# A change to a kernel

A Trainium2 kernel in raw Bass. Each change is traced through the code before it is run; then its result is given, and at the end why.

## The kernel

This version passes the check below. Parts that the changes do not touch are left out, as marked.

~~~python
from contextlib import ExitStack
import concourse.bass as bass
from concourse import mybir
P = 128
PER = 8
GE = P * PER
UNROLL = 4
COPIES = 4
HALF = PER // 2
WIN = 64
EPS = 1e-5
SLOPE = 0.2
PIECES = 2
PART = 18
# ... lines 15 to 17 left out
CAP = PART * P
FILLED = 14
TAIL = PART - FILLED
EARLY = 96
# ... lines 22 to 27 stand in the diff
BF16 = mybir.dt.bfloat16
I32 = mybir.dt.int32
AX_X = mybir.AxisListType.X
# ... lines 31 to 44 left out
def at_least(s, n):
    return (not known(s)) or s >= n
# ... lines 47 to 51 left out
def gnn_layer(nc, x, src, dst, edge, Wn, bn, Wq, bq, Wk, bk, Wv, bv, We, be, A1, b1, A2, b2,
              gamma, beta, out):
    N, D = x.shape
    E, DE = edge.shape
    H = A2.shape[1]
    assert D == P and DE == P // 2 and WIN + DE == P
    FULL = E // GE
    LAST = FULL
    NG = FULL + 1
    TAIL0 = E - GE
    AGAIN = FULL * GE - TAIL0
    TR = N // P
    NREM = N - TR * P
    NT = TR + 1
    NPAD = NT * P
    NBK = NT + 1
# ... lines 68 to 70 left out
    ZROWS = -(-(N + P) // P) * P
    CH = -(-NG // P)
    NU = NT * UNITS
# ... lines 74 to 80 stand in the diff
        if known(t) and t == TR and table.shape[0] < NPAD:
            return table[TR * P:N, :]
        top = table.shape[0] // P
        return table[0:top * P, :].rearrange("(t p) f -> p t f", p=P)[:, bass.ds(t, n), :]
    with ExitStack() as ctx:
        def sb(name, shape, dt=F32):
            return ctx.enter_context(nc.sbuf_tensor(name, shape, dt))
        def sem(name):
            return ctx.enter_context(nc.semaphore(name))
        passed = sem("passed")
        eps = sb("eps", [P, 1])
# ... lines 92 to 102 stand in the diff
        no_row = sb("no_row", [P, TAIL, RW])
        tail_mask = sb("tail_mask", [P, PER])
        h_sb = sb("h_sb", [P, NT, D])
        w2 = sb("w2", [P, D])
        win = sb("win", [P, UNROLL, 2, 2 * D])
# ... lines 108 to 115 left out
        cnt = sb("cnt", [P, NBK, PIECES])
# ... lines 117 to 119 left out
        with ExitStack() as st:
            def tmp(name, shape, dt=F32):
                return st.enter_context(nc.sbuf_tensor(name, shape, dt))
            def psum(name, shape):
                return st.enter_context(nc.psum_tensor(name, shape, F32))
# ... lines 125 to 129 left out
            we = tmp("we", [DE, D])
            a1 = tmp("a1", [P, 3, D])
            bcol = tmp("bcol", [P, 3])
            b2_b = tmp("b2_b", [P, H])
# ... lines 134 to 143 stand in the diff
            std = tmp("std", [P, NT])
            rstd = tmp("rstd", [P, NT])
            shift_x = tmp("shift_x", [P, NT])
# ... lines 147 to 158 left out
            made = sem("made")
# ... lines 160 to 166 left out
            ready = sem("ready")
# ... lines 168 to 177 left out
            span_found = sem("span_found")
            stored = [sem("stored0"), sem("stored1")]
# ... lines 180 to 188 stand in the diff
            LOOP_END = 16
            assert NSTEP - LOOP_END >= 2 * CH
# ... lines 191 to 196 left out
            with nc.Block() as block:
                @block.gpsimd
                def _(pool):
                    nc.gpsimd.memset(x_sb[:, TR, :], 0.0).then_inc(made, 1)
                    nc.gpsimd.memset(dgroup[:, CH - 1, :], 0).then_inc(made, 1)
# ... lines 202 to 207 stand in the diff
                    nc.gpsimd.memset(ones_f[:], 1.0).then_inc(made, 1)
                    nc.gpsimd.memset(win[:], 0.0).then_inc(made, 1)
                    nc.gpsimd.memset(ok_i[:], 0).then_inc(made, 1)
                    nc.gpsimd.memset(no_row[:], 0.0).then_inc(made, 1)
# ... lines 212 to 221 stand in the diff
                                            base=-AGAIN, pattern=[[1, PER]], channel_multiplier=PER).then_inc(made, 1)
# ... lines 223 to 229 stand in the diff
                        nc.gpsimd.tensor_tensor(h_sb[:, bass.ds(s * NB + (NB - 1), 1), :].rearrange("p a k -> p (a k)"),
                                                raw[:, u % 2, 0:D], bias[:, 0:D], ALU.add).then_inc(pool_tab_ready, 1)
                        if at_least(s, 2):
                            pool.wait_ge(stored[u % 2], (s - u % 2) * 16)
                        nc.gpsimd.tensor_tensor(tabs[:, u % 2, NB - 1, :], raw[:, u % 2, D:4 * D], bias[:, D:4 * D],
                                                ALU.add).then_inc(pool_tab_ready, 1)
# ... lines 236 to 300 left out
                def _(pe):
# ... lines 302 to 315 left out
                    def turn(s, u):
                        pe.wait_ge(xn_ready, s + 1)
                        if at_least(s, 2):
                            pe.wait_ge(hT_ready, s - 1)
                        for k in range(tiles(s)):
                            last = pe.transpose(ps_t[:, u % 2, k * P:(k + 1) * P], xn[:, u % 2, k, :], ident[:])
                        last.then_inc(turned, 1)
# ... lines 323 to 340 left out
                    for c in range(CH):
                        pe.matmul(ps_w[:, 0, c * P:(c + 1) * P], dmin[:, c:c + 1].to_broadcast([P, P]), ident[:],
                                  start=True, stop=True)
                        last = pe.matmul(ps_w[:, 1, c * P:(c + 1) * P], dspan[:, c:c + 1].to_broadcast([P, P]), ident[:],
# ... lines 345 to 385 left out
                def _(dve):
# ... lines 387 to 414 left out
                    def turned_weights():
# ... lines 416 to 418 left out
                        nc.vector.tensor_copy(weT[:, 0, :], ps_w[:, 0, 2 * P:2 * P + DE]).then_inc(w_copied, 1)
                        nc.vector.tensor_copy(weT[:, 1, :], ps_w[:, 0, 2 * P:2 * P + DE]).then_inc(w_copied, 1)
                    def constants():
                        dve.wait_ge(made, N_MADE)
                        nc.vector.tensor_copy(part[:, 0:2], part_i[:, 0:2]).then_inc(ready, 1)
                        nc.vector.tensor_scalar(part[0:WIN, 2:3], part_i[0:WIN, 0:1], 0.0, None, ALU.add).then_inc(ready, 1)
                        nc.vector.tensor_scalar(part[WIN:P, 2:3], part_i[WIN:P, 0:1], -float(WIN), None, ALU.add).then_inc(ready, 1)
                        nc.vector.tensor_copy(iota_f[:], iota_i[:]).then_inc(ready, 1)
# ... lines 427 to 434 stand in the diff
                        nc.vector.tensor_copy(wm[:, D:2 * D], ps_w[:, 1, 0:D])
                        nc.vector.tensor_copy(wm[:, 3 * D:4 * D], ps_w[:, 1, D:2 * D]).then_inc(ready, 1)
                        nc.vector.tensor_copy(w2[:], ps_w[:, 1, 2 * D:3 * D])
                        for u in range(UNROLL):
                            nc.vector.tensor_copy(win[0:DE, u, 0, D:2 * D], ps_w[0:DE, 1, 2 * D:3 * D])
                            op = nc.vector.tensor_copy(win[WIN:P, u, 1, D:2 * D], ps_w[WIN:P, 1, 2 * D:3 * D])
                        op.then_inc(ready, 1)
                        nc.vector.tensor_copy(bias[:, D:2 * D], ps_w[:, 0, 0:D])
                        nc.vector.tensor_tensor(bias[:, 3 * D:4 * D], bias[:, 3 * D:4 * D], ps_w[:, 0, D:2 * D],
                                                ALU.add).then_inc(ready, 1)
# ... lines 445 to 480 left out
        def in_group(s, n):
            return (not known(s)) or 0 <= s + n < NG
        def one_by_one(lo, hi, step):
            for s in range(lo, hi):
                step(s, s % UNROLL)
        def looped(eng, lo, hi, step):
            assert lo % UNROLL == 0 and (hi - lo) % UNROLL == 0
            with eng.Fori(0, (hi - lo) // UNROLL) as i:
                for k in range(UNROLL):
                    step(i * UNROLL + (lo + k), k)
        LOOPS_END = UNROLL * (LAST // UNROLL)
        def group_steps(eng, step):
            one_by_one(0, UNROLL, step)
            looped(eng, UNROLL, LOOPS_END, step)
            one_by_one(LOOPS_END, NG, step)
        with ExitStack() as st:
            def tmp(name, shape, dt=F32):
                return st.enter_context(nc.sbuf_tensor(name, shape, dt))
            def psum(name, shape):
                return st.enter_context(nc.psum_tensor(name, shape, F32))
            src_all = tmp("src_all", [P, NG, PER], I32)
            dst_all = tmp("dst_all", [P, NG, PER], I32)
            rel_all = tmp("rel_all", [P, NG, HALF, 2], BF16)
            bkt_all = tmp("bkt_all", [P, NG, PER], BF16)
# ... lines 505 to 524 stand in the diff
            edges_in = [sem(f"edges_in{u}") for u in range(UNROLL)]
            win_in = [sem(f"win_in{u}") for u in range(UNROLL)]
            padded = sem("padded")
            iota_there = sem("iota_there")
            index_chain = sem("index_chain")
            edge_turned = sem("edge_turned")
            rel_ready = sem("rel_ready")
            rel_spread = sem("rel_spread")
            feats_ready = sem("feats_ready")
# ... lines 534 to 551 stand in the diff
                    def load_indices(c):
                        g0, g1 = SEG * c, min(SEG * (c + 1), FULL)
                        if c:
                            sp.wait_ge(index_in, 32 * c)
                        for there, here in ((src, src_all), (dst, dst_all)):
                            sp.dma_start(here[:, g0:g1, :], there[g0 * GE:g1 * GE].rearrange("(g p j) -> p g j", p=P, j=PER)
                                         ).then_inc(index_in, 16)
                            if c == NSEG - 1:
                                sp.dma_start(here[:, LAST:LAST + 1, :], there[TAIL0:E].rearrange("(g p j) -> p g j", p=P, j=PER)
                                             ).then_inc(index_in, 16)
# ... lines 562 to 574 stand in the diff
                        row = sp.value_load(base_i[0:1, bass.ds(s, 1)], min_val=0, max_val=N - WIN)
                        sp.dma_start(win[WIN:P, u, 0, :], kv_tab[bass.ds(row, WIN), :]).then_inc(win_in[u], 16)
                        sp.dma_start(win[0:WIN, u, 1, :], kv_tab[bass.ds(row, WIN), :]).then_inc(win_in[u], 16)
# ... lines 578 to 583 stand in the diff
                                empty((s - first) * n + i, h)
                        one_by_one(0, UNROLL, load)
                        looped(sp, 4, 8, load)
# ... lines 587 to 596 left out
                        for c in range(4, NSEG):
                            load_indices(c)
                            looped(sp, SEG * (c - 1) + 8, SEG * c + 8 if c < NSEG - 1 else LOOPS_END, load)
                        one_by_one(LOOPS_END, NG, load)
                @block.gpsimd
                def _(pool):
# ... lines 603 to 612 stand in the diff
                    with pool.If(flag):
                        nc.gpsimd.memset(rows[:], 0.0).then_inc(padded, 1)
# ... lines 615 to 624 stand in the diff
                @block.tensor
# ... lines 626 to 640 stand in the diff
                            for x, (p0, p1) in enumerate(((0, WIN), (WIN, P))):
                                last = pe.matmul(ps_rel[p0:p1, k, :],
# ... lines 643 to 666 stand in the diff
                            pe.wait_ge(onehot_ready, s * 2 + 2)
# ... lines 668 to 712 stand in the diff
                        act.wait_ge(hot_ready, s + 1)
                        if at_least(s, UNROLL):
                            act.wait_ge(rel_spread, s - (UNROLL - 1))
                        nc.scalar.activation(rel[:, u, :, :], rel_all[:, bass.ds(s, 1), :, :].rearrange("p a k x -> p (a k) x"),
# ... lines 717 to 726 stand in the diff
                        nc.scalar.activation(rows[:, u, :, D], src_all[:, bass.ds(s, 1), :].rearrange("p a j -> p (a j)"),
                                             ACT.Copy).then_inc(lo_done, 1)
                        for k in range(HALF):
                            act.wait_ge(row_made, s * HALF + (k + 1))
                            nc.scalar.activation(
# ... lines 732 to 747 stand in the diff
                def _(dve):
                    def indices(c):
                        g0, g1 = SEG * c, min(SEG * (c + 1), NG)
# ... lines 751 to 753 left out
                        base = base_neg[:, g0:g1].rearrange("p (g k) -> p g k", k=1).to_broadcast([P, n, HALF])
# ... lines 755 to 760 left out
                        nc.vector.tensor_copy(bkt_all[:, g0:g1, :], bkt_i[:, 0:n, :]).then_inc(index_chain, 1)
                        dve.wait_ge(index_chain, 2 * c + 2)
                        if c == NSEG - 1:
                            nc.vector.tensor_tensor(bkt_all[:, LAST, :], bkt_all[:, LAST, :], dump[:], ALU.max
                                                    ).then_inc(index_chain, 1)
# ... lines 766 to 798 stand in the diff
                            return
# ... lines 800 to 837 stand in the diff
                        for c in range(1, NSEG):
                            there = SEG * (c - 1) + 32
                            if done < EARLY <= there:
# ... lines 841 to 850 stand in the diff
                            done = there
                        looped(dve, done, LOOPS_END, step)
                        one_by_one(LOOPS_END, NG, step)
                        count_piece(1, NG)
                        dve.wait_ge(ok_chain, 2)
                        nc.vector.tensor_reduce(least[:, 0:1], cnt[:, 0:NT - 1, :], AX_XY, ALU.min).then_inc(ok_chain, 1)
                        nc.vector.tensor_reduce(least[:, 1:2], cnt[:], AX_XY, ALU.max).then_inc(ok_chain, 1)
                        dve.wait_ge(ok_chain, 4)
                        nc.vector.tensor_scalar(least[:, 2:3], least[:, 0:1], float(FILLED * P), None, ALU.is_ge
                                                ).then_inc(ok_chain, 1)
# ... lines 861 to 896 left out
        def ring_count(i, k, size):
            turn = [16 * len(pieces_of(r)) for r in range(k % size, PAIR, size)]
            return i * sum(turn) + sum(turn[:k // size + 1])
        with ExitStack() as st:
            def tmp(name, shape, dt=F32):
                return st.enter_context(nc.sbuf_tensor(name, shape, dt))
            def psum(name, shape):
                return st.enter_context(nc.psum_tensor(name, shape, F32))
# ... lines 905 to 921 left out
            VRING = 9
# ... lines 923 to 933 left out
            with ExitStack() as ps1:
                ps_lo = ps1.enter_context(nc.psum_tensor("ps_lo", [P, 2, UNIT, P], F32))
                ps_z = ps1.enter_context(nc.psum_tensor("ps_z", [P, 2, UNIT, P], F32))
                ps_s = ps1.enter_context(nc.psum_tensor("ps_s", [P, 2, 512], F32))
                ps_y = ps1.enter_context(nc.psum_tensor("ps_y", [P, 2, 512], F32))
# ... lines 939 to 964 left out
        with ExitStack() as st:
            def tmp(name, shape, dt=F32):
                return st.enter_context(nc.sbuf_tensor(name, shape, dt))
            def psum(name, shape):
                return st.enter_context(nc.psum_tensor(name, shape, F32))
# ... lines 970 to 1014 left out
            with ExitStack() as ps2:
                sp_z = ps2.enter_context(nc.psum_tensor("sp_z", [P, 2, PER, P], F32))
                sp_e = ps2.enter_context(nc.psum_tensor("sp_e", [P, HALF, P], F32))
                sp_s = ps2.enter_context(nc.psum_tensor("sp_s", [P, 512], F32))
            with ExitStack() as ps2:
                sp_src = ps2.enter_context(nc.psum_tensor("sp_src", [P, PER, P], F32))
                sp_x = ps2.enter_context(nc.psum_tensor("sp_x", [P, PER, P], F32))
# ... lines 1022 to 1048 left out
        with nc.Block() as block:
# ... lines 1050 to 1132 left out
            def _(pool):
# ... lines 1134 to 1185 left out
                def with_gather():
# ... lines 1187 to 1191 left out
                    nc.gpsimd.affine_select(out=earlier[:], in_=earlier[:], compare_op=ALU.is_gt, fill=0.0,
                                            base=0, pattern=[[-1, P]], channel_multiplier=1).then_inc(sl_made, 1)
# ... lines 1194 to 1205 left out
            def _(pe):
                def spread(i, k):
                    g = i * PAIR + k
                    pe.wait_ge(lo_ready, g + 1)
                    if past(i, k - 2):
                        pe.wait_ge(one_ready, g - 1)
                    for c in range(UNIT):
                        last = pe.matmul(ps_lo[:, k % 2, c, :], lo_b[:, k % 3, c:c + 1].to_broadcast([P, P]), ident_b[:],
                                         start=True, stop=True)
                    last.then_inc(lo_spread, 1)
                def make_z(i, k):
# ... lines 1217 to 1226 left out
                    pe.matmul(ps_z[:, k % 2, :, :].rearrange("p c e -> p (c e)"), q_rows[:, b, :],
                              onehot[:, k % 2, :, :].rearrange("p c e -> p (c e)"), start=False, stop=True,
                              skip_group_check=True).then_inc(z_ready, 1)
                def heads(i, k):
# ... lines 1231 to 1234 left out
                    for c in range(UNIT):
                        j = k % UNITS * UNIT + c
                        last = pe.matmul(ps_s[:, b, j * H:(j + 1) * H], mid[:, k % 2, c, :], a2[:], start=True, stop=True)
# ... lines 1238 to 1245 left out
                def sum_step(i, k):
# ... lines 1247 to 1252 left out
                    for c in range(UNIT):
                        last = pe.matmul(ps_y[:, b, 0:D], spot[:, k % 2, c, :], v_rows[:, k % VRING, c, 0:D],
                                         start=(k % UNITS == 0 and c == 0), stop=(k % UNITS == UNITS - 1 and c == UNIT - 1),
                                         skip_group_check=True)
# ... lines 1257 to 1263 left out
                def turn1(s, u):
# ... lines 1265 to 1267 left out
                    for k in range(HALF):
                        last = pe.transpose(sp_e[:, k, :], sl_edges[:, u, 2 * k:2 * k + 2, :].rearrange("p j f -> p (j f)"), ident[:])
# ... lines 1270 to 1441 left out
                def one_hot(i, k):
                    g = i * PAIR + k
                    dve.wait_ge(lo_spread, g + 1)
                    if past(i, k - 2):
                        dve.wait_ge(z_ready, g - 1)
                    nc.vector.tensor_scalar(onehot[:, k % 2, :, :], ps_lo[:, k % 2, :, :], part[:, 0:1], None, ALU.is_equal
                                            ).then_inc(one_ready, 1)
# ... lines 1449 to 1486 left out
                def place(i, k):
                    g = i * PAIR + k
                    dve.wait_ge(v_in[k % VRING], ring_count(i, k, VRING))
                    if past(i, k - 2):
                        dve.wait_ge(y_part, g - 1)
                    for c in range(UNIT):
                        op = nc.vector.tensor_scalar(spot[:, k % 2, c, :], iota_f[:], v_rows[:, k % VRING, c, D:D + 1],
                                                     weight[:, bass.ds(g * UNIT + c, 1)], ALU.is_equal, ALU.mult)
                    op.then_inc(spot_ready, 1)
# ... lines 1496 to 1647 left out
~~~

## The check

Each version is built for the chip and then run in the instruction-level simulator with its race detector on. The run must end, and the outputs must be finite and agree with the reference within bounds. A version can fail by a data race, a semaphore race, a deadlock, NaN or inf, wrong values, a read of memory that it has not written, or a refusal by the build. The simulator fills memory that was never written with NaN and refuses most reads of bytes that still belong to an earlier tile.

## Change 1, to the kernel above

~~~diff
--- before.py
+++ after.py
@@ -22,6 +22,7 @@
 PAIR = 2 * UNITS
 RING = 6
 SEG = 64
+AHEAD = 2
 ALU = mybir.AluOpType
 ACT = mybir.ActivationFunctionType
 F32 = mybir.dt.float32
@@ -74,7 +75,7 @@
     assert E % GE and N % P and NT % 2 == 0 and PAIR % RING == 0
     q_tab = nc.dram_tensor("q_tab", [NPAD, D], F32).ap()
     kv_tab = nc.dram_tensor("kv_tab", [NPAD, 2 * D], F32).ap()
-    CUT = UNROLL * (NG // (PIECES * UNROLL)) + 1
+    CUT = UNROLL * (NG // (PIECES * UNROLL)) + AHEAD
     slots_tab = [nc.dram_tensor(f"slots{h}", [ROWS, RW], F32).ap() for h in range(PIECES)]
     acc = [nc.dram_tensor(f"acc{r}", [ZROWS, D], F32).ap() for r in range(COPIES)]
     def nodes_of(table, t, n):
@@ -92,11 +93,11 @@
         ident = sb("ident", [P, P])
         ident_b = sb("ident_b", [P, P], BF16)
         before_b = sb("before_b", [P, P], BF16)
-        after_b = sb("after_b", [P, P], BF16)
+        lower = sb("lower", [P, PER, PER])
         ones_b = sb("ones_b", [P, P], BF16)
         ones_f = sb("ones_f", [1, P])
         iota_f = sb("iota_f", [P, P])
-        start_f = sb("start_f", [P, HALF, NBK])
+        start_f = sb("start_f", [P, NBK])
         slot_of = sb("slot_of", [P, PART])
         part = sb("part", [P, 3])
         dump = sb("dump", [P, PER])
@@ -134,10 +135,10 @@
             wqT = tmp("wqT", [P, D])
             wkT = tmp("wkT", [P, D])
             weT = tmp("weT", [P, 2, DE])
-            tri_f = tmp("tri_f", [P, 2, P])
+            tri_f = tmp("tri_f", [P, P])
             part_i = tmp("part_i", [P, 3], I32)
             iota_i = tmp("iota_i", [P, P], I32)
-            start_i = tmp("start_i", [P, HALF, NBK], I32)
+            start_i = tmp("start_i", [P, NBK], I32)
             slot_of_i = tmp("slot_of_i", [P, PART], I32)
             stats = tmp("stats", [P, UNROLL, NB, 6])
             mv = tmp("mv", [P, UNROLL, NB, 2])
@@ -180,9 +181,9 @@
             last_emptied = sem("last_emptied")
             span_chain = sem("span_chain")
             span_turned = sem("span_turned")
-            N_FILLED = 12
+            N_FILLED = 13
             N_MADE = N_FILLED + 10
-            N_READY = 13
+            N_READY = 12
             ON_DVE = NB - 1
             LOADS = 16
             FIRST_LOADS = 7
@@ -202,6 +203,7 @@
                     nc.gpsimd.memset(eps[:], EPS).then_inc(made, 1)
                     nc.gpsimd.memset(ident[:], 0.0).then_inc(made, 1)
                     nc.gpsimd.memset(tri_f[:], 1.0).then_inc(made, 1)
+                    nc.gpsimd.memset(lower[:], 1.0).then_inc(made, 1)
                     nc.gpsimd.memset(tail_mask[:], 1.0).then_inc(made, 1)
                     nc.gpsimd.memset(dump[:], 0.0).then_inc(made, 1)
                     nc.gpsimd.memset(ones_b[:], 1.0).then_inc(made, 1)
@@ -212,10 +214,10 @@
                     pool.wait_ge(made, N_FILLED)
                     nc.gpsimd.affine_select(out=ident[:], in_=ident[:], compare_op=ALU.not_equal, fill=1.0,
                                             base=0, pattern=[[-1, P]], channel_multiplier=1).then_inc(made, 1)
-                    nc.gpsimd.affine_select(out=tri_f[:, 0, :], in_=tri_f[:, 0, :], compare_op=ALU.is_gt, fill=0.0,
+                    nc.gpsimd.affine_select(out=tri_f[:], in_=tri_f[:], compare_op=ALU.is_gt, fill=0.0,
                                             base=0, pattern=[[1, P]], channel_multiplier=-1).then_inc(made, 1)
-                    nc.gpsimd.affine_select(out=tri_f[:, 1, :], in_=tri_f[:, 1, :], compare_op=ALU.is_ge, fill=0.0,
-                                            base=0, pattern=[[-1, P]], channel_multiplier=1).then_inc(made, 1)
+                    nc.gpsimd.affine_select(out=lower[:], in_=lower[:], compare_op=ALU.is_gt, fill=0.0,
+                                            base=0, pattern=[[1, PER], [-1, PER]], channel_multiplier=0).then_inc(made, 1)
                     nc.gpsimd.affine_select(out=tail_mask[:], in_=tail_mask[:], compare_op=ALU.is_ge, fill=0.0,
                                             base=-AGAIN, pattern=[[1, PER]], channel_multiplier=PER).then_inc(made, 1)
                     nc.gpsimd.affine_select(out=dump[:], in_=dump[:], compare_op=ALU.is_ge, fill=float(NT),
@@ -223,7 +225,7 @@
                     nc.gpsimd.iota(part_i[:, 0:1], [[0, 1]], base=0, channel_multiplier=1).then_inc(made, 1)
                     nc.gpsimd.iota(part_i[:, 1:2], [[0, 1]], base=N, channel_multiplier=1).then_inc(made, 1)
                     nc.gpsimd.iota(iota_i[:], [[1, P]], base=0, channel_multiplier=0).then_inc(made, 1)
-                    nc.gpsimd.iota(start_i[:], [[0, HALF], [CAP, NBK]], base=0, channel_multiplier=0).then_inc(made, 1)
+                    nc.gpsimd.iota(start_i[:], [[CAP, NBK]], base=0, channel_multiplier=0).then_inc(made, 1)
                     nc.gpsimd.iota(slot_of_i[:], [[P, PART]], base=0, channel_multiplier=1).then_inc(made, 1)
                     def add_bias(s, u):
                         pool.wait_ge(raw_ready, s + 1)
@@ -427,8 +429,7 @@
                         nc.vector.tensor_copy(start_f[:], start_i[:]).then_inc(ready, 1)
                         nc.vector.tensor_copy(slot_of[:], slot_of_i[:]).then_inc(ready, 1)
                         nc.vector.tensor_copy(ident_b[:], ident[:]).then_inc(ready, 1)
-                        nc.vector.tensor_copy(before_b[:], tri_f[:, 0, :]).then_inc(ready, 1)
-                        nc.vector.tensor_copy(after_b[:], tri_f[:, 1, :]).then_inc(ready, 1)
+                        nc.vector.tensor_copy(before_b[:], tri_f[:]).then_inc(ready, 1)
                     def weights_of():
                         dve.wait_ge(w_made, 1)
                         dve.wait_ge(more_in, 16 * (LOADS - FIRST_LOADS))
@@ -505,20 +506,22 @@
             bkt_i = tmp("bkt_i", [P, SEG, PER], I32)
             rel = tmp("rel", [P, UNROLL, HALF, 2], BF16)
             edges = tmp("edges", [P, UNROLL, PER, DE])
-            even = tmp("even", [P, 2, HALF, P])
-            odd = tmp("odd", [P, 2, HALF, P])
-            hot = tmp("hot", [P, 2, PER, NBK], BF16)
-            held = tmp("held", [P, 2, HALF, NBK])
+            even = tmp("even", [P, UNROLL, HALF, P])
+            odd = tmp("odd", [P, UNROLL, HALF, P])
+            hot = tmp("hot", [P, UNROLL, PER, NBK], BF16)
+            held = tmp("held", [P, PER, NBK + PER])
+            alike = tmp("alike", [P, PER, PER])
+            base = tmp("base", [P, NBK])
+            full = tmp("full", [P, NBK])
             slot_f = tmp("slot_f", [P, UNROLL, PER])
             slot_i = tmp("slot_i", [P, UNROLL, PER], I32)
             rows = tmp("rows", [P, UNROLL, PER, RW])
             limit = tmp("limit", [P, PER])
             least = tmp("least", [P, 4])
-            ps_e = psum("ps_e", [P, HALF, P])
+            ps_e = psum("ps_e", [P, 2, HALF, P])
             ps_rel = psum("ps_rel", [P, HALF, P])
             ps_row = psum("ps_row", [P, HALF, 2, 2 * D])
             ps_rank = psum("ps_rank", [P, 512])
-            ps_iota = psum("ps_iota", [P, 512])
             index_in = sem("index_in")
             emptied = [sem(f"emptied{h}") for h in range(PIECES)]
             early_seen = sem("early_seen")
@@ -534,18 +537,22 @@
             onehot_ready = sem("onehot_ready")
             hot_ready = sem("hot_ready")
             rank_made = sem("rank_made")
-            picked = sem("picked")
+            full_ready = sem("full_ready")
+            based = sem("based")
+            held_ready = sem("held_ready")
+            alike_ready = sem("alike_ready")
             slot_chain = sem("slot_chain")
             slot_ready = sem("slot_ready")
             limit_ready = sem("limit_ready")
             row_made = sem("row_made")
             row_done = sem("row_done")
             lo_done = sem("lo_done")
-            rank_ended = sem("rank_ended")
+            base_set = sem("base_set")
             ok_chain = sem("ok_chain")
             scattered = [sem(f"scattered{u}") for u in range(UNROLL)]
             NSEG = -(-NG // SEG)
-            RK = HALF * NBK
+            IOTA0 = 4 * NBK
+            assert IOTA0 + NBK <= 512
             with nc.Block() as block:
                 @block.sync
                 def _(sp):
@@ -562,13 +569,16 @@
                     def empty(t, h):
                         sp.dma_start(slots_tab[h][bass.ds(t * CAP + FILLED * P, TAIL * P), :].rearrange("(p c) f -> p c f", p=P),
                                      no_row[:]).then_inc(emptied[h], 16)
-                    def load(s, u):
+                    def load_edges(s, u):
                         e0 = group_edges(s)
                         if at_least(s, UNROLL):
                             sp.wait_ge(edge_turned, s - (UNROLL - 1))
                             sp.sem_inc(passed, 1)
                         sp.dma_start(edges[:, u, :, :], edge[bass.ds(e0, GE), :].rearrange("(p j) f -> p j f", p=P)
                                      ).then_inc(edges_in[u], 16)
+                    def load(s, u):
+                        if in_group(s, AHEAD):
+                            load_edges(s + AHEAD, (u + AHEAD) % UNROLL)
                         if at_least(s, UNROLL):
                             sp.wait_ge(row_made, s * HALF - (UNROLL - 1) * HALF)
                         sp.sem_inc(passed, 1)
@@ -578,6 +588,8 @@
                     flag = sp.value_load(local_i[0:1, 0:1], min_val=0, max_val=1)
                     with sp.If(flag):
                         load_indices(0)
+                        load_edges(0, 0)
+                        load_edges(1, 1)
                         def load_and_empty(s, u, h, first, n):
                             load(s, u)
                             for i in range(n):
@@ -603,10 +615,10 @@
                     def scatter(s, u, h):
                         pool.wait_ge(slot_ready, s + 1)
                         pool.wait_ge(lo_done, s + 1)
-                        for k in range(HALF):
-                            pool.wait_ge(row_done, s * HALF + (k + 1))
+                        for k in range(0, HALF, 2):
+                            pool.wait_ge(row_done, s * HALF + (k + 2))
                             pool.sem_inc(passed, 1)
-                            for j in (2 * k, 2 * k + 1):
+                            for j in range(2 * k, 2 * k + 4):
                                 pool.indirect_dma_start(slots_tab[h], bass.IndirectOffsetOnAxis(slot_i[:, u, j:j + 1], 0),
                                                         rows[:, u, j, :], None).then_inc(scattered[u], 16)
                     flag = pool.value_load(local_i[0:1, 0:1], min_val=0, max_val=1)
@@ -615,10 +627,10 @@
                         one_by_one(0, UNROLL, lambda s, u: scatter(s, u, 0))
                         looped(pool, UNROLL, EARLY, lambda s, u: scatter(s, u, 0))
                         pool.wait_ge(emptied[0], 16 * TR)
-                        looped(pool, EARLY, CUT - 1, lambda s, u: scatter(s, u, 0))
+                        looped(pool, EARLY, CUT - AHEAD, lambda s, u: scatter(s, u, 0))
                         pool.wait_ge(emptied[1], 16 * TR)
-                        one_by_one(CUT - 1, CUT - 1 + UNROLL, lambda s, u: scatter(s, u, 0 if s < CUT else 1))
-                        looped(pool, CUT - 1 + UNROLL, LOOPS_END, lambda s, u: scatter(s, u, 1))
+                        one_by_one(CUT - AHEAD, CUT - AHEAD + UNROLL, lambda s, u: scatter(s, u, 0 if s < CUT else 1))
+                        looped(pool, CUT - AHEAD + UNROLL, LOOPS_END, lambda s, u: scatter(s, u, 1))
                         one_by_one(LOOPS_END, NG, lambda s, u: scatter(s, u, 1))
                         for u in range(UNROLL):
                             pool.wait_ge(scattered[u], 16 * PER * ((NG + UNROLL - 1 - u) // UNROLL))
@@ -626,15 +638,14 @@
                 def _(pe):
                     def turn(s, u):
                         pe.wait_ge(edges_in[u], count(s, u, 16))
-                        if at_least(s, 1):
-                            pe.wait_ge(feats_ready, s * 2)
+                        if at_least(s, 2):
+                            pe.wait_ge(feats_ready, s * 2 - 2)
                         for k in range(HALF):
-                            last = pe.transpose(ps_e[:, k, :], edges[:, u, 2 * k:2 * k + 2, :].rearrange("p j f -> p (j f)"),
+                            last = pe.transpose(ps_e[:, u % 2, k, :], edges[:, u, 2 * k:2 * k + 2, :].rearrange("p j f -> p (j f)"),
                                                 ident[:])
                         last.then_inc(edge_turned, 1)
                     def spread(s, u):
                         pe.wait_ge(rel_ready, s + 1)
-                        pe.wait_ge(hot_ready, s + 1)
                         if at_least(s, 1):
                             pe.wait_ge(onehot_ready, s * 2)
                         for k in range(HALF):
@@ -643,24 +654,22 @@
                                                  rel[:, u, k, x:x + 1].to_broadcast([P, WIN]),
                                                  ident_b[:], start=True, stop=True)
                         last.then_inc(rel_spread, 1)
-                    def rank(s, u, h):
-                        mine = hot[:, u % 2, HALF * h:HALF * (h + 1), :]
-                        pe.matmul(ps_rank[:, 0:RK], before_b[:], mine.rearrange("p j b -> p (j b)"), start=False, stop=False,
-                                  skip_group_check=True)
-                        for i in range(HALF - 1):
-                            n = HALF - 1 - i
-                            last = pe.matmul(ps_rank[:, (i + 1) * NBK:RK], ones_b[:], mine[:, i:i + 1, :].to_broadcast([P, n, NBK]),
-                                             start=False, stop=False, skip_group_check=True)
+                    def rank(s, u):
+                        pe.wait_ge(hot_ready, s + 1)
+                        if at_least(s, 2):
+                            pe.wait_ge(based, s - 1)
+                        c = u % 2 * 2 * NBK
+                        for j in range(PER):
+                            pe.matmul(ps_rank[:, c:c + NBK], before_b[:], hot[:, u, j, :], start=(j == 0), stop=False,
+                                      skip_group_check=True)
+                        for j in range(PER):
+                            last = pe.matmul(ps_rank[:, c + NBK:c + 2 * NBK], ones_b[:], hot[:, u, j, :], start=False,
+                                             stop=(j == PER - 1), skip_group_check=True)
                         last.then_inc(rank_made, 1)
-                    def rank_rest(s, u, h):
-                        pe.wait_ge(picked, s * 2 + (h + 1))
-                        mine = hot[:, u % 2, HALF * h:HALF * (h + 1), :]
-                        pe.matmul(ps_rank[:, 0:RK], after_b[:], mine.rearrange("p j b -> p (j b)"), start=False, stop=False,
-                                  skip_group_check=True)
-                        for i in range(1, HALF):
-                            last = pe.matmul(ps_rank[:, 0:i * NBK], ones_b[:], mine[:, i:i + 1, :].to_broadcast([P, i, NBK]),
-                                             start=False, stop=False, skip_group_check=True)
-                        last.then_inc(rank_ended, 1)
+                    def prepare(s, u):
+                        turn(s, u)
+                        spread(s, u)
+                        rank(s, u)
                     def make_rows(s, u, k):
                         if k == 0:
                             pe.wait_ge(feats_ready, s * 2 + 2)
@@ -668,45 +677,20 @@
                             pe.wait_ge(win_in[u], count(s, u, 32))
                         if at_least(s, 1):
                             pe.wait_ge(row_done, s * HALF - (HALF - 1 - k))
-                        pe.matmul(ps_row[:, k, 0, :], even[:, u % 2, k, :], win[:, u, 0, :], start=True, stop=True)
-                        pe.matmul(ps_row[:, k, 1, :], odd[:, u % 2, k, :], win[:, u, 1, :], start=True, stop=True
+                        pe.matmul(ps_row[:, k, 0, :], even[:, u, k, :], win[:, u, 0, :], start=True, stop=True)
+                        pe.matmul(ps_row[:, k, 1, :], odd[:, u, k, :], win[:, u, 1, :], start=True, stop=True
                                   ).then_inc(row_made, 1)
                     def step(s, u):
-                        v = (u + 1) % UNROLL
-                        if in_group(s, 1):
-                            turn(s + 1, v)
-                            spread(s + 1, v)
-                            rank(s + 1, v, 0)
-                        make_rows(s, u, 0)
-                        make_rows(s, u, 1)
-                        if in_group(s, 1):
-                            rank_rest(s + 1, v, 0)
-                            rank(s + 1, v, 1)
-                        make_rows(s, u, 2)
-                        make_rows(s, u, 3)
-                        if in_group(s, 1):
-                            rank_rest(s + 1, v, 1)
-                    def begin_piece(h):
-                        if h:
-                            pe.wait_ge(ok_chain, h)
-                        pe.matmul(ps_rank[:, 0:RK], ones_f[:], start_f[0:1, :, :].rearrange("p j b -> p (j b)"), start=True,
-                                  stop=False, skip_group_check=True)
+                        if in_group(s, AHEAD):
+                            prepare(s + AHEAD, (u + AHEAD) % UNROLL)
+                        for k in range(HALF):
+                            make_rows(s, u, k)
                     flag = pe.value_load(local_i[0:1, 0:1], min_val=0, max_val=1)
                     with pe.If(flag):
-                        begin_piece(0)
-                        turn(0, 0)
-                        spread(0, 0)
-                        rank(0, 0, 0)
-                        rank_rest(0, 0, 0)
-                        rank(0, 0, 1)
-                        rank_rest(0, 0, 1)
-                        one_by_one(0, UNROLL, step)
-                        looped(pe, UNROLL, EARLY, step)
-                        pe.wait_ge(early_seen, 1)
-                        looped(pe, EARLY, CUT - 1, step)
-                        begin_piece(1)
-                        looped(pe, CUT - 1, LOOPS_END, step)
-                        one_by_one(LOOPS_END, NG, step)
+                        pe.wait_ge(iota_there, 1)
+                        for s in range(AHEAD):
+                            prepare(s, s)
+                        group_steps(pe, step)
                 @block.scalar
                 def _(act):
                     def copy_rel(s, u):
@@ -717,10 +701,10 @@
                                              ACT.Copy).then_inc(rel_ready, 1)
                     def copy_feats(s, u):
                         act.wait_ge(edge_turned, s + 1)
-                        if at_least(s, 2):
-                            act.wait_ge(row_made, s * HALF - HALF)
-                        nc.scalar.activation(even[0:DE, u % 2, :, :], ps_e[0:DE, :, :], ACT.Copy).then_inc(feats_ready, 1)
-                        nc.scalar.activation(odd[WIN:P, u % 2, :, :], ps_e[WIN:P, :, :], ACT.Copy).then_inc(feats_ready, 1)
+                        if at_least(s, UNROLL):
+                            act.wait_ge(row_made, s * HALF - (UNROLL - 1) * HALF)
+                        nc.scalar.activation(even[0:DE, u, :, :], ps_e[0:DE, u % 2, :, :], ACT.Copy).then_inc(feats_ready, 1)
+                        nc.scalar.activation(odd[WIN:P, u, :, :], ps_e[WIN:P, u % 2, :, :], ACT.Copy).then_inc(feats_ready, 1)
                     def copy_rows(s, u):
                         if at_least(s, UNROLL):
                             act.wait_ge(scattered[u], count(s, u, 16 * PER, -UNROLL))
@@ -732,16 +716,17 @@
                                 rows[:, u, 2 * k:2 * k + 2, 0:2 * U0].rearrange("p j (a c) -> p j a c", a=2)[:, :, :, 0:D],
                                 ps_row[:, k, :, :].rearrange("p j (a c) -> p j a c", a=2), ACT.Copy).then_inc(row_done, 1)
                     def step(s, u):
-                        if in_group(s, 1):
-                            copy_feats(s + 1, (u + 1) % UNROLL)
-                        if in_group(s, 2):
-                            copy_rel(s + 2, (u + 2) % UNROLL)
+                        if in_group(s, AHEAD):
+                            copy_feats(s + AHEAD, (u + AHEAD) % UNROLL)
+                        if in_group(s, AHEAD + 1):
+                            copy_rel(s + AHEAD + 1, (u + AHEAD + 1) % UNROLL)
                         copy_rows(s, u)
                     flag = act.value_load(local_i[0:1, 0:1], min_val=0, max_val=1)
                     with act.If(flag):
-                        copy_rel(0, 0)
-                        copy_rel(1, 1)
-                        copy_feats(0, 0)
+                        for s in range(AHEAD + 1):
+                            copy_rel(s, s)
+                        for s in range(AHEAD):
+                            copy_feats(s, s)
                         act.wait_ge(padded, 1)
                         group_steps(act, step)
                 @block.vector
@@ -766,33 +751,44 @@
                             dve.wait_ge(index_chain, 2 * c + 3)
                     def one_hot(s, u):
                         dve.wait_ge(rel_spread, s + 1)
-                        if at_least(s, 2):
-                            dve.wait_ge(row_made, s * HALF - HALF)
-                        nc.vector.tensor_scalar(even[WIN:P, u % 2, :, :], ps_rel[WIN:P, :, :], part[WIN:P, 2:3], None,
+                        if at_least(s, UNROLL):
+                            dve.wait_ge(row_made, s * HALF - (UNROLL - 1) * HALF)
+                        nc.vector.tensor_scalar(even[WIN:P, u, :, :], ps_rel[WIN:P, :, :], part[WIN:P, 2:3], None,
                                                 ALU.is_equal).then_inc(onehot_ready, 1)
-                        nc.vector.tensor_scalar(odd[0:WIN, u % 2, :, :], ps_rel[0:WIN, :, :], part[0:WIN, 2:3], None,
+                        nc.vector.tensor_scalar(odd[0:WIN, u, :, :], ps_rel[0:WIN, :, :], part[0:WIN, 2:3], None,
                                                 ALU.is_equal).then_inc(onehot_ready, 1)
+                    def buckets(s):
+                        return bkt_all[:, bass.ds(s, 1), :].rearrange("p a j -> p (a j)")
                     def bucket(s, u):
-                        if at_least(s, 2):
-                            dve.wait_ge(rank_ended, s * 2 - 2)
-                        nc.vector.tensor_tensor(hot[:, u % 2, :, :],
-                                                ps_iota[:, 0:NBK].rearrange("p (a b) -> p a b", a=1).to_broadcast([P, PER, NBK]),
-                                                bkt_all[:, bass.ds(s, 1), :].rearrange("p a (j o) -> p (a j) o", o=1).to_broadcast([P, PER, NBK]),
+                        nc.vector.tensor_tensor(hot[:, u, :, :],
+                                                ps_rank[:, IOTA0:IOTA0 + NBK].rearrange("p (a b) -> p a b", a=1).to_broadcast([P, PER, NBK]),
+                                                buckets(s).rearrange("p (j o) -> p j o", o=1).to_broadcast([P, PER, NBK]),
                                                 ALU.is_equal).then_inc(hot_ready, 1)
+                    def compare(s, u):
+                        nc.vector.tensor_tensor(alike[:], buckets(s).rearrange("p (j o) -> p j o", o=1).to_broadcast([P, PER, PER]),
+                                                buckets(s).rearrange("p (o j) -> p o j", o=1).to_broadcast([P, PER, PER]),
+                                                ALU.is_equal).then_inc(alike_ready, 1)
                     def last_free(s, u):
-                        nc.vector.tensor_scalar(limit[:], bkt_all[:, bass.ds(s, 1), :].rearrange("p a j -> p (a j)"), float(CAP),
-                                                float(FILLED * P - 1), ALU.mult, ALU.add).then_inc(limit_ready, 1)
-                    def pick(s, u, h):
-                        dve.wait_ge(rank_made, s * 2 + (h + 1))
-                        nc.vector.tensor_tensor(held[:, h, :, :], ps_rank[:, 0:RK].rearrange("p (j b) -> p j b", j=HALF),
-                                                hot[:, u % 2, HALF * h:HALF * (h + 1), :], ALU.mult).then_inc(picked, 1)
-                        dve.wait_ge(picked, s * 2 + (h + 1))
-                        nc.vector.tensor_reduce(slot_f[:, u, HALF * h:HALF * (h + 1)], held[:, h, :, :], AX_X, ALU.add
-                                                ).then_inc(slot_chain, 1)
+                        nc.vector.tensor_scalar(limit[:], buckets(s), float(CAP), float(FILLED * P - 1), ALU.mult, ALU.add
+                                                ).then_inc(limit_ready, 1)
+                    def pick(s, u):
+                        c = u % 2 * 2 * NBK
+                        dve.wait_ge(rank_made, s + 1)
+                        if at_least(s, 1):
+                            dve.wait_ge(based, s)
+                        nc.vector.tensor_tensor(full[:], ps_rank[:, c:c + NBK], base[:], ALU.add).then_inc(full_ready, 1)
+                        dve.wait_ge(alike_ready, s + 1)
+                        nc.vector.tensor_tensor(held[:, :, NBK:NBK + PER], alike[:], lower[:], ALU.mult).then_inc(held_ready, 1)
+                        dve.wait_ge(full_ready, s + 1)
+                        nc.vector.tensor_tensor(held[:, :, 0:NBK], full[:].rearrange("p (a b) -> p a b", a=1).to_broadcast([P, PER, NBK]),
+                                                hot[:, u, :, :], ALU.mult).then_inc(held_ready, 1)
+                        nc.vector.tensor_tensor(base[:], base[:], ps_rank[:, c + NBK:c + 2 * NBK], ALU.add).then_inc(based, 1)
+                        dve.wait_ge(held_ready, s * 2 + 2)
+                        nc.vector.tensor_reduce(slot_f[:, u, :], held[:], AX_X, ALU.add).then_inc(slot_chain, 1)
                     def slots(s, u, early):
                         if at_least(s, UNROLL):
                             dve.wait_ge(scattered[u], count(s, u, 16 * PER, -UNROLL))
-                        dve.wait_ge(slot_chain, s * 2 + 2)
+                        dve.wait_ge(slot_chain, s + 1)
                         if early:
                             dve.wait_ge(limit_ready, s + 1)
                             nc.vector.tensor_tensor(slot_i[:, u, :], slot_f[:, u, :], limit[:], ALU.min).then_inc(slot_ready, 1)
@@ -800,38 +796,39 @@
                         nc.vector.tensor_scalar(slot_i[:, u, :], slot_f[:, u, :], float(ROWS - 1), None, ALU.min
                                                 ).then_inc(slot_ready, 1)
                     def count_early():
-                        dve.wait_ge(rank_ended, 2 * (EARLY + 1))
-                        nc.vector.tensor_tensor(cnt[:, :, 1], ps_rank[:, 0:NBK], start_f[:, 0, :], ALU.subtract).then_inc(early_seen, 1)
+                        dve.wait_ge(based, EARLY + AHEAD)
+                        nc.vector.tensor_tensor(cnt[:, :, 1], base[:], start_f[:], ALU.subtract).then_inc(early_seen, 1)
                         dve.wait_ge(early_seen, 1)
                         nc.vector.tensor_reduce(least[:, 3:4], cnt[:, 0:TR, 1], AX_X, ALU.max).then_inc(early_seen, 1)
                         dve.wait_ge(early_seen, 2)
+                    def begin_piece(h):
+                        nc.vector.tensor_copy(base[:], start_f[:]).then_inc(base_set, 1)
+                        dve.wait_ge(base_set, h + 1)
                     def count_piece(h, groups):
-                        dve.wait_ge(rank_ended, 2 * groups)
-                        nc.vector.tensor_tensor(cnt[:, :, h], ps_rank[:, 0:NBK], start_f[:, 0, :], ALU.subtract).then_inc(ok_chain, 1)
+                        dve.wait_ge(based, groups)
+                        nc.vector.tensor_tensor(cnt[:, :, h], base[:], start_f[:], ALU.subtract).then_inc(ok_chain, 1)
+                    def place(s, u, early):
+                        one_hot(s, u)
+                        compare(s, u)
+                        if early:
+                            last_free(s, u)
+                        pick(s, u)
+                        slots(s, u, early)
                     def step(s, u, early=False):
-                        v = (u + 1) % UNROLL
-                        if in_group(s, 1):
-                            one_hot(s + 1, v)
-                            pick(s + 1, v, 0)
-                            if early:
-                                last_free(s + 1, v)
-                        if in_group(s, 2):
-                            bucket(s + 2, (u + 2) % UNROLL)
-                        if in_group(s, 1):
-                            pick(s + 1, v, 1)
-                            slots(s + 1, v, early)
+                        if in_group(s, AHEAD + 1):
+                            bucket(s + AHEAD + 1, (u + AHEAD + 1) % UNROLL)
+                        if in_group(s, AHEAD):
+                            place(s + AHEAD, (u + AHEAD) % UNROLL, early)
                     flag = dve.value_load(local_i[0:1, 0:1], min_val=0, max_val=1)
                     with dve.If(flag):
-                        nc.vector.tensor_copy(ps_iota[:, 0:NBK], iota_f[:, 0:NBK]).then_inc(iota_there, 1)
+                        nc.vector.tensor_copy(ps_rank[:, IOTA0:IOTA0 + NBK], iota_f[:, 0:NBK]).then_inc(iota_there, 1)
                         dve.wait_ge(iota_there, 1)
                         indices(0)
-                        bucket(0, 0)
-                        bucket(1, 1)
-                        one_hot(0, 0)
-                        pick(0, 0, 0)
-                        pick(0, 0, 1)
-                        last_free(0, 0)
-                        slots(0, 0, True)
+                        begin_piece(0)
+                        for s in range(AHEAD + 1):
+                            bucket(s, s)
+                        for s in range(AHEAD):
+                            place(s, s, True)
                         early_step = lambda s, u: step(s, u, True)
                         one_by_one(0, UNROLL, early_step)
                         done = UNROLL
@@ -841,10 +838,11 @@
                                 looped(dve, done, EARLY, early_step)
                                 count_early()
                                 done = EARLY
-                            if done < CUT - 1 <= there:
-                                looped(dve, done, CUT - 1, step)
+                            if done < CUT - AHEAD <= there:
+                                looped(dve, done, CUT - AHEAD, step)
                                 count_piece(0, CUT)
-                                done = CUT - 1
+                                begin_piece(1)
+                                done = CUT - AHEAD
                             if done < there:
                                 looped(dve, done, there, early_step if there <= EARLY else step)
                             indices(c)
~~~

### Trace

**Step 1. Hunks in order.**
- `AHEAD = 2`; `CUT` becomes a multiple of four plus 2.
- `after_b` is replaced by `lower [P, PER, PER]`; `start_f`, `start_i` and `tri_f` lose a dimension.
- `N_FILLED` becomes 13 and `N_READY` 12. A memset and an affine_select for `lower` are added; the second triangle and one `ready` copy are removed.
- `even`, `odd` and `hot` go from two slots to four. `held` becomes `[P, PER, NBK + PER]`; `alike`, `base` and `full` are new.
- PSUM: `ps_e` doubles, `ps_iota` disappears, and its contents move to `ps_rank[:, IOTA0:]` with `IOTA0 = 4 * NBK`.
- Semaphores: `picked` and `rank_ended` go; `full_ready`, `based`, `held_ready`, `alike_ready` and `base_set` come.
- sp: edges load two groups ahead. pool: pairs of `k`, and bounds shifted by `AHEAD`.
- PE: `rank` writes column half `u % 2`; `rank_rest` and `begin_piece` go. ACT: features two ahead, rel three ahead.
- DVE: the running sum is held in SBUF `base`; `place` and `compare` are new.

**Step 2. Counts of the constants.** Are the sums right? One memset is added, so 12 becomes 13. The affine_selects stay equal in number (one triangle out, `lower` in), so `N_MADE = N_FILLED + 10` holds. Dropping the `after_b` copy takes 13 to 12. `lower` is finished before DVE passes `dve.wait_ge(made, N_MADE)`. Settled.

**Step 3. Does the new rank give unique slots?** `before_b` as lhsT has 1 where k < m, so columns `c:c+NBK` count equal buckets on earlier partitions over all eight j. `lower` keeps j - o > 0, so `alike * lower` counts earlier j on the same partition. `base` adds earlier groups, and the `ones_b` half gives the group's total. The sum is a bijection inside each bucket; the order within a bucket changes, but each slot is used once. Values look right.

**Step 4. Written bits.** `start=(j == 0)` clears bits over the whole bank, iota and other half included. The Trainium skill's PSUM page says only bits are cleared, not data. The second region's first matmul has `start=False`, finds clear bits and overwrites, then adds. The other half's group has already issued all its matmuls, which complete in order on PE. Contents survive.

**Step 5. DVE chains.** Each same-engine read after write needs a wait. `full` has `full_ready, s + 1`; `alike` has `alike_ready, s + 1`; `held` gets two increments and `held_ready, s * 2 + 2`; `base` has `based, s`. `begin_piece` waits `base_set, h + 1`: 1, then 2. `slot_chain` gets one per group and is waited at `s + 1`. `limit`, `held` and `alike` are overwritten by later instructions on the same FIFO engine. These waits agree.

**Step 6. Four-slot buffers.** `one_hot(4, 0)` waits `row_made >= 16 - 12 = 4`, all of group 0. `bucket(4, 0)` runs in `step(1)`, after `pick(2)` waited `rank_made >= 3`, so PE has finished reading `hot` slot 0. `copy_rel(4)` waits `rel_spread >= 1`. Each reuse is covered. For `ps_e`, `turn(2)` waits `feats_ready >= 2`, group 0's two copies, and the halves are separate 2 KiB banks (4 × 128 × 4 bytes). Fine.

**Step 7. Deadlock.** The PE preamble runs `prepare(0)`: `spread` needs `rel_ready 1`, which follows `hot_ready 1`; DVE issues three buckets before `one_hot(0)`. `prepare(1)` needs `onehot_ready 2`, from `one_hot(0)`. `prepare(2)` needs `based 1`, from `pick(0)`. In `step(s)`, `slots(s+2)` needs the scatter of s-2, whose rows were made two PE steps earlier. sp `load_edges(s+2)` needs `edge_turned >= s - 1`. No cycle appears.

**Step 8. Pieces and tails.** `CUT - AHEAD` is divisible by four. DVE stops there having placed groups up to `CUT - 1`, so `based >= CUT` holds and `begin_piece(1)` follows. Pool switches at `s < CUT`. In loops `in_group` is true for register `s`, so `s + 3` reaches `LOOPS_END + 2`, which requires `LAST % 4 >= 2`. E is not printed, so this cannot be decided here; `group_edges` is also left out. Likewise `IOTA0 + NBK <= 512` needs NBK of 102 or less, with N not printed. SBUF grows by roughly 10 KiB; the total cannot be formed.

**Step 9. Who touches the `ps_rank` bank at once?** It is `[P, 512]` fp32, 2048 bytes, exactly one bank on all four quadrants. `ps_e` 2, `ps_rel` 1, `ps_row` 4 and `ps_rank` 1 make all eight banks. Accesses now:
- PE writes group s+2 in columns `u % 2 * 2 * NBK` on;
- DVE `pick(s+1)` reads the other half;
- DVE `bucket(s+3)` reads `ps_rank[:, IOTA0:IOTA0 + NBK]`.

Can a DVE read overlap a PE write? Take s = 0. PE `rank(2)` waits `hot_ready >= 3`, met in the DVE preamble before `place(0)`, and `based >= 1`, met inside `pick(0)`. DVE then does `place(1)`: `pick(1)` waits on PE only for `rank_made >= 2` and reads `ps_rank[:, 2*NBK:4*NBK]`. PE, past `spread(2)` (which needs `onehot_ready 4`, signalled just before `pick(1)`), may be writing `ps_rank[:, 0:2*NBK]`. No wait puts these in order.

Next, `bucket(3)` in DVE `step(0)` comes after `slots(1)` and has no PE wait at all, while `rank(2)` runs its sixteen matmuls. Nothing orders that pair either.

Middle trip, s = 100: `rank(102)` needs `hot_ready 103` and `based 101`; DVE may be in `pick(101)` or `bucket(103)`. The same overlap recurs every group. On the last trips `bucket` stops but `pick` still overlaps.

**Step 10. Is disjoint-column access legal?** The Trainium skill's PSUM page states that a TensorE write and a VectorE read of one bank × quadrant at the same time raise `PSUM_COLLISION`, disjoint columns included, with readers mostly getting wrong data; the guard must be by bank. The old code kept this apart: iota had its own bank, and `rank_rest` waited `picked` before PE wrote again. The removed `picked` wait has a substitute, `based, s - 1`, only for the same column half. The `iota_there` wait orders just the initial iota write.

**Step 11. Weighing.** Addresses are ordered correctly, and values, counts and progress appear sound. The fault that stands is the unordered PE write against DVE reads in the single `ps_rank` bank, first possible at `rank(2)` against `pick(1)` or `bucket(3)`. The undecided shapes (`LAST % 4`, NBK) rank below. The forecast is a PSUM bank conflict reported as a race; the remaining doubt is whether the detector judges by bank or by bytes.

Verdict before the run: it fails with a data race (chance of passing: 33 in 100).

### Result

The version failed with a data race.

~~~text
PsumBankConflict: PSUM bank conflict (core 0): PE WRITE(ps_rank) and the earlier DVE READ(ps_rank) both use PSUM bank 7, partitions 0-31, and nothing orders them: the earlier instruction is DVE instruction #479 and engine PE is only synchronized with DVE instructions through #477.
Prior Instruction I-5609 : DVE TensorTensor out=[dt.bfloat16@hot_set+1584:[[3168, 128], [1, 792]]] in=[dt.float32@ps_rank_set+396:[[512, 128], [0, 8], [1, 99]], dt.bfloat16@bkt_all_set+16:[[3224, 128], [1, 8], [0, 99]]] op=AluOpType.is_equal  update:S[hot_ready]++1
Current Instruction I-4656 :  PE Matmult wait:S[hot_ready]>=1 out=[dt.float32@ps_rank_set:[[512, 128], [1, 99]]] in=[dt.bfloat16@hot_set:[[3168, 128], [1, 99]], dt.bfloat16@before_b_set:[[128, 128], [1, 128]]] start_tensor_calc=True stop_tensor_calc=False tile_size=(128, 128) tile_position=(0, 0) 
~~~

## Trying a fix

Step 9 found this. DVE #479, output `hot_set+1584`, is `bucket(2)` reading the iota at column 396; PE's `hot_ready>=1` matmul opens `rank(0)`. A repair can move iota off the full PSUM, into SBUF `iota_f`, and make `rank(s)` wait `based >= s`, mending `pick(s-1)` too.

~~~diff
--- before.py
+++ after.py
@@ -529,5 +529,4 @@
             win_in = [sem(f"win_in{u}") for u in range(UNROLL)]
             padded = sem("padded")
-            iota_there = sem("iota_there")
             index_chain = sem("index_chain")
             edge_turned = sem("edge_turned")
@@ -552,6 +551,5 @@
             scattered = [sem(f"scattered{u}") for u in range(UNROLL)]
             NSEG = -(-NG // SEG)
-            IOTA0 = 4 * NBK
-            assert IOTA0 + NBK <= 512
+            assert 4 * NBK <= 512
             with nc.Block() as block:
                 @block.sync
@@ -657,6 +655,6 @@
                     def rank(s, u):
                         pe.wait_ge(hot_ready, s + 1)
-                        if at_least(s, 2):
-                            pe.wait_ge(based, s - 1)
+                        if at_least(s, 1):
+                            pe.wait_ge(based, s)
                         c = u % 2 * 2 * NBK
                         for j in range(PER):
@@ -688,5 +686,4 @@
                     flag = pe.value_load(local_i[0:1, 0:1], min_val=0, max_val=1)
                     with pe.If(flag):
-                        pe.wait_ge(iota_there, 1)
                         for s in range(AHEAD):
                             prepare(s, s)
@@ -762,5 +759,5 @@
                     def bucket(s, u):
                         nc.vector.tensor_tensor(hot[:, u, :, :],
-                                                ps_rank[:, IOTA0:IOTA0 + NBK].rearrange("p (a b) -> p a b", a=1).to_broadcast([P, PER, NBK]),
+                                                iota_f[:, 0:NBK].rearrange("p (a b) -> p a b", a=1).to_broadcast([P, PER, NBK]),
                                                 buckets(s).rearrange("p (j o) -> p j o", o=1).to_broadcast([P, PER, NBK]),
                                                 ALU.is_equal).then_inc(hot_ready, 1)
@@ -822,6 +819,4 @@
                     flag = dve.value_load(local_i[0:1, 0:1], min_val=0, max_val=1)
                     with dve.If(flag):
-                        nc.vector.tensor_copy(ps_rank[:, IOTA0:IOTA0 + NBK], iota_f[:, 0:NBK]).then_inc(iota_there, 1)
-                        dve.wait_ge(iota_there, 1)
                         indices(0)
                         begin_piece(0)
~~~

`bucket` then reads no PSUM, and `rank` and `pick` alternate on the bank through `rank_made` and `based`. `pick(s-1)` needs `rank(s-1)` and older scatters and loads, none of them behind `rank(s)`, so the stricter wait closes no cycle. The message gives NBK 99 and NG 403: 396 columns fit, and LAST % 4 is 2, so the `s + 3` look-ahead stays in range. The main risk is a later fault that stopping at `rank(0)` hid. Chance of passing: 85 in 100.

The patched version failed with a data race.

~~~text
RaceCondition: Single-core race (core 0)
WRITE(limit) without proper synchronization with prior op READ(limit) which is DVE instruction #488, but this WRITE is only synchronized with DVE instructions through #487.
Prior Instruction I-5624 : DVE TensorTensor wait:S[limit_ready]>=1 out=[dt.int32@slot_i_set:[[32, 128], [1, 8]]] in=[dt.float32@slot_f_set:[[32, 128], [1, 8]], dt.float32@limit_set:[[8, 128], [1, 8]]] op=AluOpType.min  update:S[slot_ready]++1
Current Instruction I-5629 : DVE TensorScalarPtr out=[dt.float32@limit_set:[[8, 128], [1, 8]]] in=[dt.bfloat16@bkt_all_set+8:[[3224, 128], [1, 8]], 2304, 1791] op0=AluOpType.mult reverse0=False op1=AluOpType.add reverse1=False apply_transpose=False is_tensor_scalar_addr=False is_scalar_tensor_tensor=False is_tensor_tensor_scan=False negate_second_output=False  update:S[limit_ready]++1
~~~

### A second try, on top of the first

The first fault is gone: DVE has passed #488, and the message names no PSUM bank. A fault that it hid now shows. #488 is the `ALU.min` in `slots(0, 0, True)`, which reads `limit`. The write comes from `last_free(1, 1)`: it reads `bkt_all` at offset 8. Between them `one_hot(1)` and `compare(1)` bring no wait on anything at or after #488. The change put `last_free` before `pick`; formerly a `picked` wait preceded it. After `pick(s)` its `full_ready >= s + 1` wait covers `slots(s-1)`, so swapping the two lines suffices. The same slip stands at CUT: `count_piece(0, CUT)` reads `base` and `begin_piece(1)` overwrites it with no wait between. The old `begin_piece` waited `ok_chain, h`; it needs that wait again.

~~~diff
--- before.py
+++ after.py
@@ -800,4 +800,6 @@
                         dve.wait_ge(early_seen, 2)
                     def begin_piece(h):
+                        if h:
+                            dve.wait_ge(ok_chain, h)
                         nc.vector.tensor_copy(base[:], start_f[:]).then_inc(base_set, 1)
                         dve.wait_ge(base_set, h + 1)
@@ -808,7 +810,7 @@
                         one_hot(s, u)
                         compare(s, u)
+                        pick(s, u)
                         if early:
                             last_free(s, u)
-                        pick(s, u)
                         slots(s, u, early)
                     def step(s, u, early=False):
~~~

`slots` still waits `limit_ready, s + 1`, and no count changes. `ok_chain` is 1 after `count_piece(0, CUT)`, so the new wait is met and the later wait for 2 stands. The other reused DVE tiles are covered: `alike` and `full` by `held_ready`, `held` by `slot_chain`, `base` inside `pick` by `full_ready`. Left-out lines and the long loops, not yet run, hold the remaining risk. Chance of passing: 84 in 100.

The patched version passed the check.

The run confirms both steps together: the bank conflict and the `limit` race are gone. It does not confirm the added `ok_chain` wait alone, and nothing was run on a chip. The patch cures the faults. It gives up the overlap of `rank(s)` with `pick(s-1)` that the two column halves were meant to allow; with one group at a time in the bank, the choice `u % 2` in `c` now serves nothing.

## Why change 1 failed

The rule is in the Trainium skill's PSUM page: order engines by bank and quadrant, not by address. Before the change, the iota had a bank of its own in `ps_iota`, and `rank_rest` waited for `picked` before PE wrote `ps_rank` again.

The second fault has its own rule, which the checker applies within one engine too: a VectorE or ScalarE write over a tile needs a wait or an explicit drain that covers the last read of it. Being later in DVE's queue does not count. Before the change, the `picked` wait inside `pick(s + 1, v, 0)` came between `slots` of one group and `last_free` of the next.

A chip would be harmed by the first fault if the two accesses overlap: that page reports error 1004 and mostly wrong data for the reader. Whether the unordered overwrite of `limit` gives wrong data on a chip is not shown here; the message reports only that the checker found no wait. Not run on a chip.

The trace in hindsight. Steps 9 and 10 decided the first fault. Step 11 is false: "first possible at `rank(2)` against `pick(1)` or `bucket(3)`". It is possible at `rank(0)`, which waits for `hot_ready` 1, against `bucket(1)` or `bucket(2)`. Its "Addresses are ordered correctly" is false too, for the reuse of `limit`.

Step 5 is false where it rests the reuse of `limit` on "later instructions on the same FIFO engine" and concludes "These waits agree". The second run reported exactly that reuse. For `held` and `alike` the conclusion holds, but by the waits on `slot_chain` and `held_ready`, not by queue order. Step 5 also passed over the overwrite of `base` in `begin_piece(1)`, to which the patched version gives a wait.

The printed shapes settle step 8's doubts about `LAST % 4` and NBK. The `bkt_all` row is 3224 = 403 × 8, so NG = 403, LAST = 402 and `LAST % 4` is 2. NBK = 99 gives 495, within 512. `group_edges` was left out.

To carry over. When VectorE or ScalarE accesses a PSUM bank that TensorE writes, check every such access in the preamble and the loop against the matmuls by bank and quadrant. A wait that counts an earlier read does not cover the later reads. When instructions of one engine are reordered or their waits removed, look again for the wait between each tile's last read and its next write.
